# A change to a kernel

A Trainium2 kernel in raw Bass. Each change is traced through the code before it is run; then its result is given, and at the end why.

## The inputs

The reference program's inputs, by name, type and shape:

~~~text
L0_attn_hidden_states: float32 [1, 1024, 512]
L0_attn_qkv_w: float32 [12288, 512]
L0_attn_out_w: float32 [512, 4096]
L0_attn_gate_w: float32 [4096, 512]
L0_attn_norm_w: float32 [4096]
L0_ffn_w1: float32 [1376, 512]
L0_ffn_w3: float32 [1376, 512]
L0_ffn_w2: float32 [512, 1376]
L0_ffn_lora_A1: float32 [16, 512]
L0_ffn_lora_B1: float32 [1376, 16]
L0_ffn_lora_A3: float32 [16, 512]
L0_ffn_lora_B3: float32 [1376, 16]
L0_ffn_lora_A2: float32 [16, 1376]
L0_ffn_lora_B2: float32 [512, 16]
L1_attn_w_qkv: float32 [1536, 512]
L1_attn_q_ln_w: float32 [512]
L1_attn_q_ln_b: float32 [512]
L1_attn_k_ln_w: float32 [512]
L1_attn_k_ln_b: float32 [512]
L1_attn_w_out: float32 [512, 512]
L1_ffn_inter_w: float32 [512, 2048]
L1_ffn_inter_b: float32 [2048]
L1_ffn_output_w: float32 [2048, 512]
L1_ffn_output_b: float32 [512]
~~~

## The kernel

This version passes the check below. Parts that the changes do not touch are left out, as marked.

~~~python
import concourse.bass as bass
from concourse import mybir
from contextlib import ExitStack
F32 = mybir.dt.float32
F32R = mybir.dt.float32r
BF16 = mybir.dt.bfloat16
ALU = mybir.AluOpType
ACT = mybir.ActivationFunctionType
AX = mybir.AxisListType
P = 128
T = 1024
NT = T // P
D = 512
KT = D // P
BANK = 512
# ... lines 16 to 24 left out
LR = 96
LORA_SCALE = 2.0
H1, DH1 = 32, 16
CLIP = 8.0
F1 = 2048
NF1 = F1 // P
def split_hi(engine, hi, src):
    return engine.tensor_scalar(hi, src, 1.0, 0.0, ALU.mult, ALU.add)
# ... lines 33 to 60 left out
        nc.vector.tensor_tensor(b["xh_l"][:, :, t * P:(t + 1) * P],
                                b["ps"][:, t, :].rearrange("p (k q) -> p k q", k=KT),
                                b["xh_h"][:, :, t * P:(t + 1) * P], ALU.subtract).then_inc(s("ln_lo"), 1)
# ... lines 64 to 72 left out
    nc.gpsimd.tensor_scalar(b["shift"][:, one], b["meanvar"][:, t, 0:1], b["rstd"][:, one], -1.0, ALU.mult, ALU.mult
                            ).then_inc(s("ln_shift"), 1)
# ... lines 75 to 91 left out
            last = nc.tensor.transpose(b["ps"][:, t, k * P:(k + 1) * P], b["xn"][:, t % 2, k * P:(k + 1) * P],
                                       b["ident"][:, :])
        last.then_inc(s("ln_transposed"), 1)
def mm3(nc, out, w_hi, w_lo, x_hi, x_lo, start, stop):
    nc.tensor.matmul(out, w_hi, x_hi, start=start, stop=False)
    nc.tensor.matmul(out, w_hi, x_lo, start=False, stop=False)
    return nc.tensor.matmul(out, w_lo, x_hi, start=False, stop=stop)
def stage_attention0(nc, top, x_dram, wqkgv, wout, cst_dram, normw_dram):
    ctx = ExitStack()
    with ctx:
        def sb(name, shape, dt=F32):
            return ctx.enter_context(nc.sbuf_tensor(f"a0_{name}", shape, dt))
        s = Sems(nc, ctx, "a0")
        ps = ctx.enter_context(nc.psum_tensor("a0_ps", [P, 8, BANK], F32))
# ... lines 106 to 109 left out
        xh_h, xh_l = sb("xh_h", [P, KT, T], F32R), sb("xh_l", [P, KT, T], F32R)
        raw = sb("raw", [P, W4 + 512])
        w_h, w_l = sb("w_h", [P, G4, W4], F32R), sb("w_l", [P, G4, W4], F32R)
# ... lines 113 to 117 left out
        qT, kT, qdT = sb("qT", [P, T]), sb("kT", [P, T]), sb("qdT", [P, T])
# ... lines 119 to 132 left out
        ident = top["ident"]
        heads_of = lambda ap: ap.rearrange("p (c q) -> p c q", c=NC)
        block = ctx.enter_context(nc.Block())
        PROJ = [0, 7, 10, 13]
        Q_UNIT, K_UNIT, G_UNIT = [0, 1, 0, 1], [1, 0, 1, 0], [0, 1, 0, 1]
        @block.sync
        def _(sp):
# ... lines 140 to 174 left out
        def _(pool):
# ... lines 176 to 225 left out
        def _(act):
# ... lines 227 to 259 left out
        def _(dve):
# ... lines 261 to 346 left out
        def _(pe):
# ... lines 348 to 407 left out
            def score(n, first):
                pe.wait_ge(s("k_ready"), n + 1)
                if not first:
                    pe.wait_ge(s("state_done"), n)
                for c in range(NC):
                    q = slice(c * P, (c + 1) * P)
                    last = nc.tensor.transpose(TU[:, q], kT[:, q], ident[:, :])
                last.then_inc(s("keys_turned"), 1)
                if not first:
                    pe.wait_ge(s("gated"), n)
                for c in range(NC):
                    q = slice(c * P, (c + 1) * P)
                    last = nc.tensor.matmul(SC[:, q], kT[:, q], qT[:, q], start=True, stop=True)
                last.then_inc(s("scores_done"), 1)
# ... lines 422 to 478 left out
def stage_ffn0(nc, top, w1_dram, w3_dram, w2_dram, lora_a_dram, lora_b2_dram):
    ctx = ExitStack()
    with ctx:
        def sb(name, shape, dt=F32):
            return ctx.enter_context(nc.sbuf_tensor(f"f0_{name}", shape, dt))
        s = Sems(nc, ctx, "f0")
        ps = ctx.enter_context(nc.psum_tensor("f0_ps", [P, 8, BANK], F32))
        H1, H3, DELTA, OUT = ps[:, 0, :], ps[:, 1, :], ps[:, 2, :], 4
        xh_h, xh_l = sb("xh_h", [P, KT, T], F32R), sb("xh_l", [P, KT, T], F32R)
        WC = 512 + P
        raw = {w: sb(f"raw{w}", [P, WC]) for w in (1, 3, 2)}
        w_h = {w: sb(f"w{w}_h", [P, WC], F32R) for w in (1, 3, 2)}
        w_l = {w: sb(f"w{w}_l", [P, 512], F32R) for w in (1, 3, 2)}
# ... lines 492 to 496 left out
        low = sb("low", [LR, 2, T])
# ... lines 498 to 503 left out
        block = ctx.enter_context(nc.Block())
# ... lines 505 to 507 left out
        w_dram = {1: w1_dram, 3: w3_dram, 2: w2_dram}
        FREED = {1: "w1_split", 3: "w3_split", 2: "w2_merged"}
        @block.sync
        def _(sp):
# ... lines 512 to 523 left out
        def _(pool):
# ... lines 525 to 571 left out
            def turn(step):
                split_a2(step)
                split(1, step + 1)
                split_w2(step)
                split(3, step + 1)
# ... lines 577 to 582 left out
        def _(act):
# ... lines 584 to 596 left out
        def _(dve):
# ... lines 598 to 632 left out
        def _(pe):
# ... lines 634 to 683 left out
                    step(f + n0, half, False, False)
            out(False, True, 2 * NF0)
def stage_attention1(nc, top, a):
    ctx = ExitStack()
# ... lines 688 to 700 stand in the diff
            return ctx.enter_context(nc.sbuf_tensor(f"a1q_{name}", shape, dt))
        s = Sems(nc, ctx, "a1q")
        ps = ctx.enter_context(nc.psum_tensor("a1q_ps", [P, 8, BANK], F32))
# ... lines 704 to 720 stand in the diff
            for c in range(3):
                if c:
# ... lines 723 to 730 stand in the diff
                pool.wait_ge(s("raw_in"), 16 * c + 16)
                for k in tiles:
                    w = slice(k * D, (k + 1) * D)
                    split_hi(nc.gpsimd, w_h[:, c % 2, w], raw[:, w]).then_inc(s("w_hi"), 1)
# ... lines 735 to 737 left out
            def moments(m):
                r = slice(m % R, m % R + 1)
                pool.wait_ge(s("stats"), m + 1)
                nc.gpsimd.tensor_scalar(ve[:, r], mv[:, m % R, 1:2], 1.0, EPS, ALU.mult, ALU.add).then_inc(s("ve"), 1)
                pool.wait_ge(s("ve"), m + 1)
                nc.gpsimd.tensor_tensor(rs[:, r], ve[:, r], top["neg_half"][:, 0:1], ALU.pow).then_inc(s("rs"), 1)
# ... lines 744 to 812 stand in the diff
                    ln_tensor(nc, pe, s, b, (FIRST,))
                pe.wait_ge(s("w_split"), k + 1)
                for m in range(FIRST):
                    if k == 0:
                        pe.wait_ge(s("ln_lo"), m + 1)
                    part(m, k)
            for m in range(FIRST, 3 * NT):
# ... lines 820 to 832 stand in the diff
PAIRS = H1 // 2
# ... lines 834 to 900 stand in the diff
            return ctx.enter_context(nc.sbuf_tensor(f"a1h_{name}", shape, dt))
        s = Sems(nc, ctx, "a1h")
        ps = ctx.enter_context(nc.psum_tensor("a1h_ps", [P, 8, BANK], F32))
        S = [ps[:, 2 * i:2 * i + 2, :] for i in range(2)]
        M = [ps[:, 4 + i, :] for i in range(3)]
# ... lines 906 to 919 stand in the diff
        osb = [sb(f"osb{i}", [P, BANK]) for i in range(2)]
# ... lines 921 to 1000 stand in the diff
                width = STEPS[n][2]
                skip = max(0, 2 * P - width)
                nc.scalar.activation(pr[n % SLOTS][:, 2 * i:2 * i + 2, 0:width], S[at % 2][:, :, skip:skip + width],
                                     ACT.Exp, scale=0.25).then_inc(s("score_taken"), 1)
            def take_output(g, half):
                act.wait_ge(s("values_done"), NS * g + (4, NS)[half])
                if g:
                    act.wait_ge(s("max_made"), MAX_AT[("out", g - 1, half)] + 1)
                nc.scalar.copy(osb[half][:, :], O).then_inc(s("o_taken"), 1)
# ... lines 1010 to 1029 stand in the diff
            nc.vector.memset(O, 0.0).then_inc(s("o_clear"), 1)
# ... lines 1031 to 1043 stand in the diff
                        out=masked[:, at % 3, 0:width], in0=M[at % 3][:, 0:width], in1=mask[:, BANK - width:],
                        scale=-1.0, scalar=BIG, op0=ALU.add, op1=ALU.min, accum_out=to).then_inc(s("max_taken"), 1)
                else:
                    nc.vector.tensor_reduce(to, M[at % 3][:, 0:width], AX.X, ALU.max, negate=True
                                            ).then_inc(s("max_taken"), 1)
                if k == NP - 1:
                    dve.wait_ge(s("max_taken"), at + 1)
                    nc.vector.tensor_tensor(mx[p % 2][:, :].rearrange("p (h t) -> p h t", h=2), mx2[p % 2][:, :, :, 0],
                                            mx2[p % 2][:, :, :, 1], ALU.min).then_inc(s("combined"), 1)
            def max_row(p):
                at = MAX_AT[("row", p)]
                dve.wait_ge(s("max_made"), at + 1)
                if p >= 2:
                    dve.wait_ge(s(f"max_in{(p - 2) % SETS}"), 32 * ((p - 2) // SETS + 1))
                nc.vector.tensor_copy(crow[p % 2][:, :], M[at % 3][0:2 * NT, 0:P]).then_inc(s("max_taken"), 1)
            def output(g, half):
                at = MAX_AT[("out", g, half)]
                dve.wait_ge(s("max_made"), at + 1)
                rows = M[at % 3].rearrange("p (t h d) -> p t h d", t=4, h=4)
                if g or half:
                    dve.wait_ge(s("max_taken"), MAX_AT[("out", g, 0) if half else ("out", g - 1, 1)] + 1)
                nc.vector.reciprocal(rsum[:, :, :, :], rows[:, :, :, DH1:V1]).then_inc(s("rsum_ready"), 1)
# ... lines 1066 to 1069 left out
                                        ).then_inc(s("max_taken"), 1)
            def pieces(p, k0, k1):
                for k in range(k0, k1 if p < PAIRS else k0):
                    maximum(p, k)
            pieces(0, 0, NP)
# ... lines 1075 to 1122 stand in the diff
                for h in range(2):
                    rows = slice(ROWS * h, ROWS * (h + 1))
                    last = nc.tensor.matmul(out[:, h, 0:w], KTs[p % SETS][rows, kt * P:(kt + 1) * P],
                                            QT[p % SETS][rows, q0 + width - w:q0 + width], start=True,
                                            stop=not (steepest and kt * P == q0))
                if steepest and kt * P == q0:
                    if n == 0:
                        pe.wait_ge(s("later_ready"), 2)
                    for h in range(2):
                        last = nc.tensor.matmul(out[:, h, w - width:w - width + P], identb[:, :], laterb[:, :],
                                                start=False, stop=True)
                last.then_inc(s("score_made"), 1)
# ... lines 1135 to 1141 stand in the diff
                w = max(width, 2 * P)
                nc.tensor.matmul(out[:, 0:w], QT[p % SETS][rows, t * P:(t + 1) * P],
                                 KTs[p % SETS][rows, c * BANK:c * BANK + w], start=True, stop=True
                                 ).then_inc(s("max_made"), 1)
            def max_row(p):
                at = MAX_AT[("row", p)]
                pe.wait_ge(s("combined"), p + 1)
                out = max_bank(at)
# ... lines 1150 to 1169 stand in the diff
                                            stop=n == 3 or n == NS - 1, tile_position=(0, 32 * j))
                last.then_inc(s("values_done"), 1)
            def pieces(p, k0, k1):
                for k in range(k0, k1 if p < PAIRS else k0):
                    piece(p, k)
# ... lines 1175 to 1218 stand in the diff
            output(QUADS - 1, 1)
def attention1_out(nc, top, attn, w_dram):
    ctx = ExitStack()
    with ctx:
        def sb(name, shape, dt=F32):
            return ctx.enter_context(nc.sbuf_tensor(f"a1o_{name}", shape, dt))
        s = Sems(nc, ctx, "a1o")
        ps = ctx.enter_context(nc.psum_tensor("a1o_ps", [P, 8, BANK], F32))
        t_h, t_l = sb("t_h", [P, KT, T], F32R), sb("t_l", [P, KT, T], F32R)
        raw = sb("raw", [P, KT * D])
        w_h, w_l = sb("w_h", [P, KT * D], F32R), sb("w_l", [P, KT * D], F32R)
        x = top["x"]
        block = ctx.enter_context(nc.Block())
        bank = lambda t: ps[:, t, :].rearrange("p (k q) -> p k q", k=KT)
        @block.sync
        def _(sp):
            for k in range(KT):
                w = slice(k * D, (k + 1) * D)
                sp.dma_start(raw[:, w], w_dram[:, w]).then_inc(s(f"raw_in{k}"), 16)
        @block.gpsimd
        def _(pool):
            for k in range(KT):
                w = slice(k * D, (k + 1) * D)
                pool.wait_ge(s(f"raw_in{k}"), 16)
                split_hi(nc.gpsimd, w_h[:, w], raw[:, w]).then_inc(s("w_hi"), 1)
                pool.wait_ge(s("w_hi"), k + 1)
                nc.gpsimd.tensor_tensor(w_l[:, w], raw[:, w], w_h[:, w], ALU.subtract).then_inc(s("w_split"), 1)
        @block.scalar
        def _(act):
            for t in range(NT):
                act.wait_ge(s("turned"), t + 1)
                nc.scalar.copy(t_h[:, :, t * P:(t + 1) * P], bank(t)).then_inc(s("hi"), 1)
        @block.vector
        def _(dve):
            for t in range(NT):
                dve.wait_ge(s("hi"), t + 1)
                nc.vector.tensor_tensor(t_l[:, :, t * P:(t + 1) * P], bank(t), t_h[:, :, t * P:(t + 1) * P],
                                        ALU.subtract).then_inc(s("lo"), 1)
            for t in range(NT):
                dve.wait_ge(s("out_done"), t + 1)
                nc.vector.tensor_tensor(x[:, t, :], x[:, t, :], ps[:, t, :], ALU.add).then_inc(s("added"), 1)
            dve.wait_ge(s("added"), NT)
        @block.tensor
        def _(pe):
# ... lines 1263 to 1267 left out
            def part(t, k):
                q, w = slice(t * P, (t + 1) * P), slice(k * D, (k + 1) * D)
                return mm3(nc, ps[:, t, :], t_h[:, k, q], t_l[:, k, q], w_h[:, w], w_l[:, w], k == 0, k == KT - 1)
# ... lines 1271 to 1280 left out
def stage_ffn1(nc, top, w1_dram, w2_dram, b1_dram, b2_dram, out_dram):
    ctx = ExitStack()
    with ctx:
        def sb(name, shape, dt=F32):
            return ctx.enter_context(nc.sbuf_tensor(f"f1_{name}", shape, dt))
        s = Sems(nc, ctx, "f1")
        ps = ctx.enter_context(nc.psum_tensor("f1_ps", [P, 8, BANK], F32))
        OUT = 4
        xh_h, xh_l = sb("xh_h", [P, KT, T], F32R), sb("xh_l", [P, KT, T], F32R)
        raw = {w: sb(f"raw{w}", [P, 2, 512]) for w in (1, 2)}
        w_h = {w: sb(f"w{w}_h", [P, 2, 512], F32R) for w in (1, 2)}
        w_l = {w: sb(f"w{w}_l", [P, 2, 512], F32R) for w in (1, 2)}
# ... lines 1293 to 1298 left out
        block = ctx.enter_context(nc.Block())
        w_dram = {1: w1_dram, 2: w2_dram}
        PAIRS = NF1 // 2
        @block.sync
        def _(sp):
# ... lines 1304 to 1321 left out
        def _(pool):
# ... lines 1323 to 1348 left out
        def _(act):
# ... lines 1350 to 1364 left out
        def _(dve):
# ... lines 1366 to 1386 left out
        def _(pe):
# ... lines 1388 to 1407 left out
            for half in range(2):
# ... lines 1409 to 1417 left out
                else:
                    ln_tensor(nc, pe, s, b, range(6, NT))
                    pe.wait_ge(s("ln_lo"), NT)
# ... lines 1421 to 1426 left out
def program(nc, a, out):
    ctx = ExitStack()
    with ctx:
        def sb(name, shape, dt=F32):
            return ctx.enter_context(nc.sbuf_tensor(name, shape, dt))
        top = {
# ... lines 1433 to 1441 left out
def decays():
    import numpy as np
    base = 1.0 / 2.0 ** (8.0 / H0)
# ... lines 1445 to 1447 left out
    for h in range(H0):
# ... lines 1449 to 1452 left out
        c[h, :, 2 * P + 1] = np.exp(-slope[h] * P)
    return c.astype(np.float32).reshape(NG, G4, P, CST)
def alibi():
    import numpy as np
# ... lines 1457 to 1473 stand in the diff
    qkv = f["L0_attn_qkv_w"].reshape(NG, G4, 3, DH0, KT, P)
    gate = f["L0_attn_gate_w"].reshape(NG, G4, DH0, KT, P)
    across = lambda w: w.transpose(0, 1, 4, 3, 2).reshape(NG, G4, P, 512)
    v = qkv[:, :, 2].transpose(0, 3, 4, 1, 2).reshape(NG, KT, P, 512)
# ... lines 1478 to 1480 left out
        for at in (0, 32, 64):
# ... lines 1482 to 1486 left out
        return np.concatenate([t, lb], axis=-1)
# ... lines 1488 to 1490 left out
    return {
        "f0_w1": hidden_tiles(f["L0_ffn_w1"], f["L0_ffn_lora_B1"]),
        "f0_w3": hidden_tiles(f["L0_ffn_w3"], f["L0_ffn_lora_B3"]),
        "f0_w2": np.concatenate([w2, a2], axis=-1),
# ... lines 1495 to 1501 stand in the diff
        "f1_w2": f["L1_ffn_output_w"].reshape(NF1, P, D),
        "f1_b1": f["L1_ffn_inter_b"].reshape(NF1, P).T,
        "f1_b2": f["L1_ffn_output_b"].reshape(1, D),
        "x_in": f["L0_attn_hidden_states"].reshape(T, D),
# ... lines 1506 to 1524 left out
~~~

## The check

Each version is built for the chip and then run in the instruction-level simulator with its race detector on. The run must end, and the outputs must be finite and agree with the reference within bounds. A version can fail by a data race, a semaphore race, a deadlock, NaN or inf, wrong values, a read of memory that it has not written, or a refusal by the build. The simulator fills memory that was never written with NaN and refuses most reads of bytes that still belong to an earlier tile. The race detector takes semaphore waits and drains, with what follows from them, as order. Queue order serves between TensorE's matmuls and transposes, except in the row-tile case below; on another engine it does not order a compute instruction's write after an earlier compute instruction's read, whatever the distance. It also counts as data races, when nothing orders them, two engines on one PSUM bank and 32-partition quadrant, reads included; two matmuls from different row tiles of one tiling mode into one bank and quadrant; and two Pool instructions in which different Q7 cores both read or both write the same 16 partitions, the cores being counted from each operand's start partition. A wait on an engine's compute instruction covers its earlier compute instructions. Most reads of SBUF or PSUM bytes last written under another tensor's name are refused, padding included.

## Change 1, to the kernel above

~~~diff
--- before.py
+++ after.py
@@ -688,13 +688,15 @@
     with ctx:
         def sb(name, shape, dt=F32):
             return ctx.enter_context(nc.sbuf_tensor(f"a1_{name}", shape, dt))
-        q1, k1 = sb("q1", [P, NT, D]), sb("k1", [P, NT, D])
+        turned = {n: sb(n, [P, KT, T], F32R) for n in ("q_h", "q_l", "k_h", "k_l")}
         v1 = sb("v1", [P, NT, H1, DH1 + 1])
-        attention1_qkv(nc, top, q1, k1, v1, a["a1_wqkv"], a["a1_ln"])
+        attention1_qkv(nc, top, turned, v1, a["a1_wqkv"], a["a1_ln"])
         attn = sb("attn", [P, NT, D])
-        attention1_heads(nc, top, q1, k1, v1, attn, a)
+        attention1_heads(nc, top, turned, v1, attn, a)
         attention1_out(nc, top, attn, a["a1_wout"])
-def attention1_qkv(nc, top, q1, k1, v1, w_dram, ln_dram):
+TURNS = [(m, 8 * c + 4 * half, b) for c, half, m in ((0, 0, 7), (0, 1, 10), (1, 0, 14), (1, 1, 18)) for b in range(KT)]
+TURNS = [(m + b // 2, first, b) for m, first, b in TURNS]
+def attention1_qkv(nc, top, turned, v1, w_dram, ln_dram):
     ctx = ExitStack()
     with ctx:
         def sb(name, shape, dt=F32):
@@ -704,17 +706,23 @@
         xh_h, xh_l = sb("xh_h", [P, KT, T], F32R), sb("xh_l", [P, KT, T], F32R)
         raw = sb("raw", [P, KT * D])
         w_h, w_l = sb("w_h", [P, 2, KT * D], F32R), sb("w_l", [P, 2, KT * D], F32R)
-        wb = sb("wb", [P, 4, D])
-        R = 4
+        wb = sb("wb", [P, 4, KT])
+        R = 8
         FIRST = 3
+        PROJ = 6
         cl = sb("cl", [P, R, D])
+        full = sb("full", [P, 2, BANK])
         st, mv = sb("st", [P, R, 6]), sb("mv", [P, R, 2])
         ve, rs, sh = sb("ve", [P, R]), sb("rs", [P, R]), sb("sh", [P, R])
         b = dict(top, ps=ps, xh_h=xh_h, xh_l=xh_l, xn=sb("xn", [P, 2, D]))
         block = ctx.enter_context(nc.Block())
         QK = 2 * NT
-        def whole(m):
-            return (q1, k1)[m // NT][:, m % NT, :]
+        def units(m):
+            return [u for u, (at, _, _) in enumerate(TURNS) if at == m]
+        def target(u, part):
+            _, first, feature = TURNS[u]
+            c, t = first // NT, first % NT
+            return turned["qk"[c] + part][:, feature, t * P:t * P + BANK]
         by_head = lambda ap: ap.rearrange("p (h d) -> p h d", h=H1)
         @block.sync
         def _(sp):
@@ -723,8 +731,7 @@
                     sp.wait_ge(s("w_split"), KT * c)
                 sp.dma_start(raw[:, :], w_dram[c]).then_inc(s("raw_in"), 16)
                 if c == 0:
-                    for i in range(4):
-                        sp.dma_start(wb[:, i, :], ln_dram[i:i + 1, :].to_broadcast([P, D])).then_inc(s("wb_in"), 16)
+                    sp.dma_start(wb[:, :, :], ln_dram).then_inc(s("wb_in"), 16)
         @block.gpsimd
         def _(pool):
             def split(c, tiles=range(KT)):
@@ -744,69 +751,95 @@
                 pool.wait_ge(s("rs"), m + 1)
                 nc.gpsimd.tensor_scalar(sh[:, r], mv[:, m % R, 0:1], rs[:, r], -1.0, ALU.mult, ALU.mult
                                         ).then_inc(s("sh"), 1)
-            def scale(m):
-                pool.wait_ge(s("normed"), m + 1)
-                nc.gpsimd.tensor_tensor(cl[:, m % R, :], cl[:, m % R, :], wb[:, 2 * (m // NT), :], ALU.mult
-                                        ).then_inc(s("scaled"), 1)
+            def low(u):
+                pool.wait_ge(s("full"), u + 1)
+                nc.gpsimd.tensor_tensor(target(u, "_l"), full[:, u % 2, :], target(u, "_h"), ALU.subtract
+                                        ).then_inc(s("turned_lo"), 1)
             for t in range(NT):
                 ln_gpsimd(nc, pool, s, b, t)
                 if FIRST - 1 <= t < FIRST - 1 + KT:
                     split(0, (t - FIRST + 1,))
             split(1)
-            pool.wait_ge(s("wb_in"), 64)
-            for m in range(QK + 1):
-                if m < QK:
-                    moments(m)
-                if m >= 1:
-                    scale(m - 1)
-                if m == 3:
+            for m in range(QK):
+                moments(m)
+                for u in units(m):
+                    low(u)
+                if m == 8:
                     pool.wait_ge(s("proj_done"), NT)
                     split(2)
+            for m in range(QK, 3 * NT):
+                for u in units(m):
+                    low(u)
         @block.scalar
         def _(act):
             ln_scalar(nc, act, s, b)
-            for m in range(QK):
-                r = m % R
-                act.wait_ge(s("sh"), m + 1)
-                nc.scalar.activation(cl[:, r, :], cl[:, r, :], ACT.Identity, bias=sh[:, r:r + 1],
-                                     scale=rs[:, r:r + 1]).then_inc(s("normed"), 1)
+            def high(u):
+                _, first, feature = TURNS[u]
+                c = first // NT
+                act.wait_ge(s("turned"), u + 1)
+                if u == 0:
+                    act.wait_ge(s("wb_in"), 16)
+                nc.scalar.activation(target(u, "_h"), ps[:, PROJ + u % 2, :], ACT.Identity,
+                                     bias=wb[:, 2 * c + 1, feature:feature + 1], scale=wb[:, 2 * c, feature:feature + 1]
+                                     ).then_inc(s("turned_hi"), 1)
+            for m in range(3 * NT):
+                for u in units(m):
+                    high(u)
+                if m < QK:
+                    r = m % R
+                    act.wait_ge(s("sh"), m + 1)
+                    nc.scalar.activation(cl[:, r, :], cl[:, r, :], ACT.Identity, bias=sh[:, r:r + 1],
+                                         scale=rs[:, r:r + 1]).then_inc(s("normed"), 1)
         @block.vector
         def _(dve):
             nc.vector.memset(v1[:, :, :, DH1:DH1 + 1], 1.0).then_inc(s("ones"), 1)
             ln_vector(nc, dve, s, b)
-            dve.wait_ge(s("wb_in"), 64)
-            def shift(m):
-                dve.wait_ge(s("scaled"), m + 1)
-                nc.vector.tensor_tensor(whole(m), cl[:, m % R, :], wb[:, 2 * (m // NT) + 1, :], ALU.add
-                                        ).then_inc(s("shifted"), 1)
+            def whole(u):
+                _, first, feature = TURNS[u]
+                c = first // NT
+                dve.wait_ge(s("turned_hi"), u + 1)
+                if u >= 2:
+                    dve.wait_ge(s("turned_lo"), u - 1)
+                nc.vector.tensor_scalar(full[:, u % 2, :], ps[:, PROJ + u % 2, :], wb[:, 2 * c, feature:feature + 1],
+                                        wb[:, 2 * c + 1, feature:feature + 1], ALU.mult, ALU.add
+                                        ).then_inc(s("full"), 1)
             for m in range(3 * NT):
                 r = m % R
                 dve.wait_ge(s("proj_done"), m + 1)
                 if m < QK:
                     if m >= R:
-                        dve.wait_ge(s("shifted"), m - R + 1)
-                    nc.vector.tensor_scalar(cl[:, r, :], ps[:, m % 8, :], CLIP, -CLIP, ALU.min, ALU.max
+                        dve.wait_ge(s("turned"), sum(first < m - R + 1 for _, first, _ in TURNS))
+                    nc.vector.tensor_scalar(cl[:, r, :], ps[:, m % PROJ, :], CLIP, -CLIP, ALU.min, ALU.max
                                             ).then_inc(s("clipped"), 1)
                     dve.wait_ge(s("clipped"), m + 1)
                     nc.vector.bn_stats(st[:, r, :], cl[:, r, :]).then_inc(s("st"), 1)
                     dve.wait_ge(s("st"), m + 1)
                     nc.vector.bn_aggr(mv[:, r, :], st[:, r, :]).then_inc(s("stats"), 1)
                 else:
-                    nc.vector.tensor_scalar(v1[:, m % NT, :, 0:DH1], by_head(ps[:, m % 8, :]), CLIP, -CLIP,
+                    nc.vector.tensor_scalar(v1[:, m % NT, :, 0:DH1], by_head(ps[:, m % PROJ, :]), CLIP, -CLIP,
                                             ALU.min, ALU.max).then_inc(s("clipped"), 1)
-                if 2 <= m < QK + 2:
-                    shift(m - 2)
-            dve.wait_ge(s("shifted"), QK)
+                for u in units(m):
+                    whole(u)
             dve.wait_ge(s("clipped"), 3 * NT)
             dve.wait_ge(s("ones"), 1)
         @block.tensor
         def _(pe):
             def part(m, k):
                 c, t, w = m // NT, slice((m % NT) * P, (m % NT + 1) * P), slice(k * D, (k + 1) * D)
-                last = mm3(nc, ps[:, m % 8, :], xh_h[:, k, t], xh_l[:, k, t], w_h[:, c % 2, w], w_l[:, c % 2, w],
+                last = mm3(nc, ps[:, m % PROJ, :], xh_h[:, k, t], xh_l[:, k, t], w_h[:, c % 2, w], w_l[:, c % 2, w],
                            k == 0, k == KT - 1)
                 if k == KT - 1:
                     last.then_inc(s("proj_done"), 1)
+            def turn(u):
+                _, first, feature = TURNS[u]
+                pe.wait_ge(s("normed"), first + 4)
+                if u >= 2:
+                    pe.wait_ge(s("full"), u - 1)
+                for i in range(4):
+                    last = nc.tensor.transpose(ps[:, PROJ + u % 2, i * P:(i + 1) * P],
+                                               cl[:, (first + i) % R, feature * P:(feature + 1) * P],
+                                               top["ident"][:, :])
+                last.then_inc(s("turned"), 1)
             ln_tensor(nc, pe, s, b, range(FIRST))
             for k in range(KT):
                 if k == KT - 1:
@@ -820,13 +853,16 @@
                 if m < NT:
                     ln_tensor(nc, pe, s, b, range(m + 1, min(m + 2, NT)))
                     pe.wait_ge(s("ln_lo"), m + 1)
-                else:
+                if m >= NT:
                     pe.wait_ge(s("w_split"), KT * (m // NT + 1))
-                    pe.wait_ge(s("clipped"), m - 7)
+                if m >= PROJ:
+                    pe.wait_ge(s("clipped"), m - PROJ + 1)
                 for k in range(KT):
                     part(m, k)
+                for u in units(m):
+                    turn(u)
 AUG = 16
-MAXROW = 4
+MAXROW = 2
 ROWS = AUG + 3 * DH1
 BIG = 1e30
 QUADS = H1 // 4
@@ -834,67 +870,60 @@
 STEPS = [(kt, kt * P, BANK - kt * P) for kt in range(4)]
 STEPS += [(kt, max(BANK, kt * P), T - max(BANK, kt * P)) for kt in range(NT)]
 NS = len(STEPS)
-PIECES = [(t, 0, (t + 1) * P, True) for t in range(4)]
-for _t in range(4, NT):
-    PIECES += [(_t, 0, BANK, False), (_t, 1, (_t - 3) * P, True)]
+PIECES = [(4, 0, BANK, False), (0, 0, P, True), (5, 0, BANK, False), (4, 1, P, True),
+          (6, 0, BANK, False), (1, 0, 2 * P, True), (7, 0, BANK, False), (5, 1, 2 * P, True),
+          (3, 0, BANK, True), (2, 0, 3 * P, True), (7, 1, BANK, True), (6, 1, 3 * P, True)]
 PIECES = [(h, *piece) for piece in PIECES for h in range(2)]
 NP = len(PIECES)
+AHEAD = 8
 def counted():
-    score_at, max_at = {}, {}
-    def score(*item):
-        score_at[item] = len(score_at)
-    def turned(p):
-        if p < PAIRS:
-            score("k", p)
-            score("q", p)
+    at = {}
+    def count(*item):
+        at[item] = len(at)
     def pieces(p, k0, k1):
         for k in range(k0, k1 if p < PAIRS else k0):
-            max_at[(p, k)] = len(max_at)
-    def other(*item):
-        max_at[item] = len(max_at)
-    for p in range(3):
-        turned(p)
+            count(p, k)
     pieces(0, 0, NP)
     pieces(1, 0, 2)
-    other("row", 0)
+    count("row", 0)
     pieces(1, 2, NP)
+    pieces(2, 0, 2)
+    count("row", 1)
+    pieces(2, 2, AHEAD)
     for g in range(QUADS):
-        for n in range(NS):
-            score(g, n, 0)
-            if n == 0:
-                turned(2 * g + 3)
-            score(g, n, 1)
-            if n == 7:
-                turned(2 * g + 4)
         p, q = 2 * g + 2, 2 * g + 3
-        pieces(p, 0, 2)
-        other("row", 2 * g + 1)
-        pieces(p, 2, 18)
+        pieces(p, AHEAD, 16)
         if g:
-            other("out", g - 1, 1)
-        pieces(p, 18, NP)
+            count("out", g - 1, 1)
+        pieces(p, 16, NP)
         pieces(q, 0, 2)
         if p < PAIRS:
-            other("row", p)
-        pieces(q, 2, 10)
-        other("out", g, 0)
-        pieces(q, 10, NP)
-    other("out", QUADS - 1, 1)
-    return score_at, max_at
-SCORE_AT, MAX_AT = counted()
+            count("row", p)
+        pieces(q, 2, 8)
+        count("out", g, 0)
+        pieces(q, 8, NP)
+        pieces(q + 1, 0, 2)
+        if q < PAIRS:
+            count("row", q)
+        pieces(q + 1, 2, AHEAD)
+    count("out", QUADS - 1, 1)
+    return at
+MAX_AT = counted()
 def paced(g):
-    first = MAX_AT[("row", 2 * g + 1)] - (2 if g < QUADS - 1 else 0)
-    last = MAX_AT[("row", 2 * g + 3)] - 2 if g < QUADS - 2 else MAX_AT[("row", 2 * g + 3)] if g < QUADS - 1 else len(MAX_AT) - 1
-    worth = [PIECES[i[1]][3] + 80 if isinstance(i[0], int) else 300 for i in list(MAX_AT)[first:last]]
-    marks = [sum(worth[:i]) / sum(worth) for i in range(len(worth))]
-    length = 2 * sum(2 * n + 100 for _, _, n in STEPS)
-    upto, now = [], 1500
+    if g == QUADS - 1:
+        return [0] * 2 + [1] * 9 + [2] * 13
+    items = list(MAX_AT)
+    first = MAX_AT[(2 * g + 2, AHEAD)]
+    last = MAX_AT[(2 * g + 4, AHEAD)] if g < QUADS - 2 else MAX_AT[("row", 2 * g + 3)] + 1
+    worth = [PIECES[i[1]][3] + 70 if isinstance(i[0], int) else 350 for i in items[first:last]]
+    length = sum(2 * n + 100 for _, _, n in STEPS) * 2
+    upto, now = [], 0
     for _, _, n in STEPS:
         for _ in range(2):
             now += 2 * n + 100
-            upto.append(sum(m * length < now for m in marks))
-    return upto[:-1] + [len(marks)]
-def attention1_heads(nc, top, q1, k1, v1, attn, a):
+            upto.append(sum(sum(worth[:i]) * length < now * sum(worth) for i in range(len(worth))))
+    return upto
+def attention1_heads(nc, top, turned, v1, attn, a):
     ctx = ExitStack()
     with ctx:
         def sb(name, shape, dt=F32):
@@ -906,14 +935,15 @@
         O = ps[:, 7, :]
         V1 = DH1 + 1
         SETS, SLOTS = 5, 4
-        qs, ks = [[sb(f"{n}s{i}", [P, NT, 2, ROWS]) for i in range(2)] for n in ("q", "k")]
         QT, KTs = [[sb(f"{n}T{i}", [P, T], F32R) for i in range(SETS)] for n in ("Q", "K")]
         pr = [sb(f"pr{i}", [P, 4, BANK]) for i in range(SLOTS)]
-        steep = sb("steep", [P, H1, 4])
+        kslope, qslope = sb("kslope", [2 * H1, T], F32R), sb("qslope", [P, T], F32R)
+        KBASE, QBASE = 3 * H1, 3 * H1 + AUG
+        raw = [attn[:, 2 * i:2 * i + 2, :].rearrange("p t d -> p (t d)") for i in range(2)]
         mask = sb("mask", [P, BANK])
         later = sb("later", [P, P])
         identb, laterb = sb("identb", [P, P], BF16), sb("laterb", [P, P], BF16)
-        masked = sb("masked", [P, 3, BANK])
+        masked = sb("masked", [P, 3, BANK], BF16)
         mx2 = [sb(f"mx2_{i}", [P, 2, NT, 2]) for i in range(2)]
         mx = [sb(f"mx{i}", [P, 2 * NT]) for i in range(2)]
         crow = [sb(f"crow{i}", [2 * NT, P], F32R) for i in range(2)]
@@ -921,80 +951,74 @@
         rsum = sb("rsum", [P, 4, 4, 1])
         ident = top["ident"]
         block = ctx.enter_context(nc.Block())
-        last_tile = lambda g: (12 * g + 4, 12 * g + 12)
-        def taken(g, half):
-            return 2 * g + half + 1
+        def score_at(g, n, i):
+            return 2 * NS * g + 2 * n + i
         @block.sync
         def _(sp):
-            for i in range(2):
-                sp.dma_start(qs[i][:, :, :, 0:AUG], a["a1_q_aug"]).then_inc(s(f"aug_in{i}"), 16)
-                sp.dma_start(ks[i][:, :, :, 0:AUG], a["a1_k_aug"]).then_inc(s(f"aug_in{i}"), 16)
-                if i == 0:
-                    sp.dma_start(steep[:, :, :], a["a1_steep"]).then_inc(s("steep_in"), 16)
-            sp.dma_start(mask[:, :], a["a1_mask"]).then_inc(s("mask_in"), 16)
-            sp.dma_start(later[:, :], a["a1_later"]).then_inc(s("later_in"), 16)
-            for p in range(PAIRS):
+            def stack(p):
+                if p >= PAIRS:
+                    return
+                if p >= SETS:
+                    g, i = divmod(p - SETS, 2)
+                    sp.wait_ge(s("score_made"), score_at(g, NS - 1, i) + 1)
+                    sp.wait_ge(s("max_made"), MAX_AT[(p - SETS, NP - 1)] + 1)
+                landed = s(f"stack_in{p % SETS}")
+                for h in range(2):
+                    kT, qT = KTs[p % SETS].bitcast(F32), QT[p % SETS].bitcast(F32)
+                    block, first = divmod((2 * p + h) * DH1, P)
+                    rows = slice(first, first + DH1)
+                    at = [ROWS * h + AUG + n * DH1 for n in range(4)]
+                    for n, (k, q) in enumerate((("k_h", "q_h"), ("k_l", "q_h"), ("k_h", "q_l"))):
+                        sp.dma_start(kT[at[n]:at[n + 1], :], turned[k].bitcast(F32)[rows, block, :]).then_inc(landed, 16)
+                        sp.dma_start(qT[at[n]:at[n + 1], :], turned[q].bitcast(F32)[rows, block, :]).then_inc(landed, 16)
+                    if p == 0 and h == 0:
+                        sp.wait_ge(s("slopes_round"), 2)
+                    e, r = 2 * p + h, ROWS * h
+                    if p < SETS:
+                        sp.dma_start(kT[r:r + AUG, :], qslope.bitcast(F32)[KBASE:KBASE + AUG, :]).then_inc(s("base_in"), 16)
+                        sp.dma_start(qT[r:r + AUG, :], qslope.bitcast(F32)[QBASE:QBASE + AUG, :]).then_inc(s("base_in"), 16)
+                        sp.wait_ge(s("base_in"), 32 * e + 32)
+                    sp.dma_start(kT[r + 3:r + 5, :], kslope.bitcast(F32)[2 * e:2 * e + 2, :]).then_inc(landed, 16)
+                    sp.dma_start(qT[r:r + 3, :], qslope.bitcast(F32)[3 * e:3 * e + 3, :]).then_inc(landed, 16)
+            def max_row(p):
                 sp.wait_ge(s("max_taken"), MAX_AT[("row", p)] + 1)
                 for h in range(2):
                     row = ROWS * h + MAXROW
                     sp.dma_start(QT[p % SETS][row:row + 1, :].bitcast(F32).rearrange("o (t q) -> o t q", t=NT),
                                  crow[p % 2][NT * h:NT * h + NT, :].bitcast(F32)).then_inc(s(f"max_in{p % SETS}"), 16)
+            sp.dma_start(raw[0][:, :], a["a1_qslope"]).then_inc(s("slope_in"), 16)
+            sp.dma_start(raw[1][0:2 * H1, :], a["a1_kslope"]).then_inc(s("slope_in"), 16)
+            stack(0)
+            sp.dma_start(mask[:, :], a["a1_mask"]).then_inc(s("mask_in"), 16)
+            sp.dma_start(later[:, :], a["a1_later"]).then_inc(s("later_in"), 16)
+            for p in range(1, SETS):
+                stack(p)
+            max_row(0)
+            max_row(1)
+            for g in range(QUADS - 1):
+                max_row(2 * g + 2)
+                stack(2 * g + 5)
+                max_row(2 * g + 3)
+                stack(2 * g + 6)
         @block.gpsimd
         def _(pool):
-            def gather(p):
-                i = p % 2
-                if p >= 2:
-                    pool.wait_ge(s("score_made"), SCORE_AT[("q", p - 2)] + 1)
-                else:
-                    pool.wait_ge(s(f"aug_in{i}"), 32)
-                cols = slice(p * 2 * DH1, (p + 1) * 2 * DH1)
-                q = q1[:, :, cols].rearrange("p t (h d) -> p t h d", h=2)
-                k = k1[:, :, cols].rearrange("p t (h d) -> p t h d", h=2)
-                part = lambda tile, n: tile[i][:, :, :, AUG + n * DH1:AUG + (n + 1) * DH1]
-                split_hi(nc.gpsimd, part(ks, 0).bitcast(F32R), k).then_inc(s("k_hi"), 1)
-                split_hi(nc.gpsimd, part(ks, 2).bitcast(F32R), k).then_inc(s("gathered"), 1)
-                split_hi(nc.gpsimd, part(qs, 0).bitcast(F32R), q).then_inc(s("q_hi"), 1)
-                split_hi(nc.gpsimd, part(qs, 1).bitcast(F32R), q).then_inc(s("gathered"), 1)
-                heads = slice(2 * p, 2 * p + 2)
-                if p == 0:
-                    pool.wait_ge(s("steep_in"), 16)
-                for n in range(2):
-                    nc.gpsimd.tensor_copy(ks[i][:, :, :, 2 * n + 1], steep[:, None, heads, 2 + n].to_broadcast([P, NT, 2])
-                                          ).then_inc(s("gathered"), 1)
-                    nc.gpsimd.tensor_copy(qs[i][:, :, :, 2 * n], steep[:, None, heads, n].to_broadcast([P, NT, 2])
-                                          ).then_inc(s("gathered"), 1)
-                pool.wait_ge(s("k_hi"), p + 1)
-                nc.gpsimd.tensor_tensor(part(ks, 1), k, part(ks, 0), ALU.subtract).then_inc(s("gathered"), 1)
-                pool.wait_ge(s("q_hi"), p + 1)
-                nc.gpsimd.tensor_tensor(part(qs, 2), q, part(qs, 0), ALU.subtract).then_inc(s("gathered"), 1)
             def select(g, n, i):
-                pool.wait_ge(s("score_taken"), SCORE_AT[(g, n, i)] + 1)
+                pool.wait_ge(s("score_taken"), score_at(g, n, i) + 1)
                 tri = pr[n % SLOTS][:, 2 * i:2 * i + 2, 0:P]
                 nc.gpsimd.affine_select(tri, tri, [[0, 2], [1, P]], ALU.is_ge, 0.0, base=0, channel_multiplier=-1
                                         ).then_inc(s("selected"), 1)
-            for p in range(4):
-                gather(p)
+            pool.wait_ge(s("slope_in"), 32)
+            split_hi(nc.gpsimd, qslope[:, :], raw[0]).then_inc(s("slopes_round"), 1)
+            split_hi(nc.gpsimd, kslope[:, :], raw[1][0:2 * H1, :]).then_inc(s("slopes_round"), 1)
+            pool.wait_ge(s("slopes_round"), 2)
             for g in range(QUADS):
-                for n in range(4):
-                    for i in range(2):
-                        select(g, n, i)
-                for p in (2 * g + 4, 2 * g + 5):
-                    if p < PAIRS:
-                        gather(p)
-                for n in range(8, NS):
+                for n in (0, 1, 2, 3, 8, 9, 10, 11):
                     for i in range(2):
                         select(g, n, i)
         @block.scalar
         def _(act):
-            def turned(p):
-                if p < PAIRS:
-                    for kind, tiles in (("k", KTs), ("q", QT)):
-                        at = SCORE_AT[(kind, p)]
-                        act.wait_ge(s("score_made"), at + 1)
-                        nc.scalar.copy(tiles[p % SETS][:, :], S[at % 2].rearrange("p a b -> p (a b)")
-                                       ).then_inc(s("score_taken"), 1)
             def exp(g, n, i):
-                at = SCORE_AT[(g, n, i)]
+                at = score_at(g, n, i)
                 act.wait_ge(s("score_made"), at + 1)
                 if NS * g + n >= SLOTS:
                     act.wait_ge(s("values_done"), NS * g + n - SLOTS + 1)
@@ -1010,20 +1034,14 @@
             nc.scalar.copy(identb[:, :], ident[:, :]).then_inc(s("later_ready"), 1)
             act.wait_ge(s("later_in"), 16)
             nc.scalar.copy(laterb[:, :], later[:, :]).then_inc(s("later_ready"), 1)
-            for p in range(3):
-                turned(p)
             for g in range(QUADS):
                 for n in range(NS):
                     exp(g, n, 0)
-                    if n == 0:
-                        turned(2 * g + 3)
-                    exp(g, n, 1)
                     if n == 1 and g:
                         take_output(g - 1, 1)
                     if n == 5:
                         take_output(g, 0)
-                    if n == 7:
-                        turned(2 * g + 4)
+                    exp(g, n, 1)
             take_output(QUADS - 1, 1)
         @block.vector
         def _(dve):
@@ -1031,13 +1049,14 @@
             for i in range(2):
                 nc.vector.memset(mx2[i][:, :, :, :], BIG).then_inc(s("mx2_clear"), 1)
             dve.wait_ge(s("mx2_clear"), 2)
-            dve.wait_ge(s("mask_in"), 16)
             def maximum(p, k):
                 at = MAX_AT[(p, k)]
                 h, t, c, width, diagonal = PIECES[k]
                 dve.wait_ge(s("max_made"), at + 1)
                 if k == 0 and p >= 2:
                     dve.wait_ge(s("combined"), p - 1)
+                if k == 0 and p == 0:
+                    dve.wait_ge(s("mask_in"), 16)
                 to = mx2[p % 2][:, h, t, c:c + 1]
                 if diagonal:
                     nc.vector.tensor_tensor_reduce(
@@ -1075,48 +1094,41 @@
             pieces(1, 0, 2)
             max_row(0)
             pieces(1, 2, NP)
+            pieces(2, 0, 2)
+            max_row(1)
+            pieces(2, 2, AHEAD)
             for g in range(QUADS):
                 p, q = 2 * g + 2, 2 * g + 3
-                pieces(p, 0, 2)
-                max_row(2 * g + 1)
-                pieces(p, 2, 18)
+                pieces(p, AHEAD, 16)
                 if g:
                     output(g - 1, 1)
-                pieces(p, 18, NP)
+                pieces(p, 16, NP)
                 pieces(q, 0, 2)
                 if p < PAIRS:
                     max_row(p)
-                pieces(q, 2, 10)
+                pieces(q, 2, 8)
                 output(g, 0)
-                pieces(q, 10, NP)
+                pieces(q, 8, NP)
+                pieces(q + 1, 0, 2)
+                if q < PAIRS:
+                    max_row(q)
+                pieces(q + 1, 2, AHEAD)
             output(QUADS - 1, 1)
         @block.tensor
         def _(pe):
             pe.wait_ge(s("o_clear"), 1)
-            def score_slot(at):
-                if at >= 2:
-                    pe.wait_ge(s("score_taken"), at - 1)
-                return S[at % 2]
             def max_bank(at):
                 if at >= 3:
                     pe.wait_ge(s("max_taken"), at - 2)
                 return M[at % 3]
-            def turn(p):
-                if p >= PAIRS:
-                    return
-                pe.wait_ge(s("gathered"), 8 * p + 8)
-                for kind, src in (("k", ks), ("q", qs)):
-                    out = score_slot(SCORE_AT[(kind, p)])
-                    for t in range(NT):
-                        last = nc.tensor.transpose(out[:, t // 4, (t % 4) * P:(t % 4 + 1) * P],
-                                                   src[p % 2][:, t, :, :].rearrange("p h c -> p (h c)"), ident[:, :])
-                    last.then_inc(s("score_made"), 1)
             def score(g, n, i):
                 p = 2 * g + i
                 if n == 0:
                     pe.wait_ge(s(f"max_in{p % SETS}"), 32 * (p // SETS + 1))
-                at = SCORE_AT[(g, n, i)]
-                out = score_slot(at)
+                at = score_at(g, n, i)
+                if at >= 2:
+                    pe.wait_ge(s("score_taken"), at - 1)
+                out = S[at % 2]
                 kt, q0, width = STEPS[n]
                 w = max(width, 2 * P)
                 steepest = g == 0
@@ -1135,7 +1147,7 @@
             def piece(p, k):
                 at = MAX_AT[(p, k)]
                 if k == 0:
-                    pe.wait_ge(s("score_taken"), SCORE_AT[("q", p)] + 1)
+                    pe.wait_ge(s(f"stack_in{p % SETS}"), 256 * (p // SETS + 1))
                 out = max_bank(at)
                 h, t, c, width, _ = PIECES[k]
                 rows = slice(ROWS * h, ROWS * (h + 1))
@@ -1150,20 +1162,20 @@
                 nc.tensor.transpose(out[0:2 * NT, 0:P], mx[p % 2][:, :], ident[:, :]).then_inc(s("max_made"), 1)
             def output(g, half):
                 at = MAX_AT[("out", g, half)]
-                pe.wait_ge(s("o_taken"), taken(g, half))
+                pe.wait_ge(s("o_taken"), 2 * g + half + 1)
                 out = max_bank(at)
                 for t in range(4):
                     last = nc.tensor.transpose(out[:, t * P:(t + 1) * P], osb[half][:, t * P:(t + 1) * P], ident[:, :])
                 last.then_inc(s("max_made"), 1)
             def values(g, n):
                 kt, q0, width = STEPS[n]
-                pe.wait_ge(s("score_taken"), SCORE_AT[(g, n, 1)] + 1)
+                pe.wait_ge(s("score_taken"), score_at(g, n, 1) + 1)
                 if n < 4 or n >= 8:
                     pe.wait_ge(s("selected"), 16 * g + 2 * (n if n < 4 else n - 4) + 2)
                 if n == 4:
-                    pe.wait_ge(s("o_taken"), taken(g, 0))
+                    pe.wait_ge(s("o_taken"), 2 * g + 1)
                 elif n == 0 and g:
-                    pe.wait_ge(s("o_taken"), taken(g - 1, 1))
+                    pe.wait_ge(s("o_taken"), 2 * g)
                 for j in range(4):
                     last = nc.tensor.matmul(O[32 * j:32 * j + V1, BANK - width:BANK], v1[:, kt, 4 * g + j, :],
                                             pr[n % SLOTS][:, j, 0:width], start=kt == 0,
@@ -1175,44 +1187,44 @@
                     yield
             def maxima(g):
                 p, q = 2 * g + 2, 2 * g + 3
-                yield from pieces(p, 0, 2)
-                yield max_row(2 * g + 1)
-                yield from pieces(p, 2, 18)
+                yield from pieces(p, AHEAD, 16)
                 if g:
                     yield output(g - 1, 1)
-                yield from pieces(p, 18, NP)
+                yield from pieces(p, 16, NP)
                 yield from pieces(q, 0, 2)
                 if p < PAIRS:
                     yield max_row(p)
-                yield from pieces(q, 2, 10)
+                yield from pieces(q, 2, 8)
                 yield output(g, 0)
-                yield from pieces(q, 10, NP)
-            turn(0)
-            turn(1)
+                yield from pieces(q, 8, NP)
+                yield from pieces(q + 1, 0, 2)
+                if q < PAIRS:
+                    yield max_row(q)
+                yield from pieces(q + 1, 2, AHEAD)
             for k in range(NP):
                 piece(0, k)
             piece(1, 0)
             piece(1, 1)
             max_row(0)
-            turn(2)
             for k in range(2, NP):
                 piece(1, k)
+            piece(2, 0)
+            piece(2, 1)
+            max_row(1)
+            for k in range(2, AHEAD):
+                piece(2, k)
             for g in range(QUADS):
                 made, strand = 0, maxima(g)
                 for u, upto in enumerate(paced(g)):
                     n, i = u // 2, u % 2
                     score(g, n, i)
-                    if u == 0:
-                        turn(2 * g + 3)
-                    for _ in range(upto - made):
-                        next(strand)
-                    made = upto
                     if i == 0 and n >= 2:
                         values(g, n - 2)
                     elif i == 0 and g:
                         values(g - 1, NS - 2 + n)
-                    if u == 15:
-                        turn(2 * g + 4)
+                    for _ in range(upto - made):
+                        next(strand)
+                    made = upto
                 assert next(strand, "over") == "over"
             for n in (NS - 2, NS - 1):
                 values(QUADS - 1, n)
@@ -1457,17 +1469,18 @@
     slopes = (1.0 / 2.0 ** (np.arange(1, H1 + 1) * (8.0 / H1))).astype(np.float32)
     hi = (slopes.view(np.uint32) & np.uint32(0xFFFFF000)).view(np.float32)
     lo = slopes - hi
-    steep = np.stack([4 * hi, 4 * lo, -4 * hi, -4 * lo], axis=-1)
-    n, t = np.arange(P), np.arange(NT)
-    q_aug, k_aug = np.zeros((2, P, NT, 2, AUG), np.float32)
-    q_aug[..., 1] = q_aug[..., 3] = (P * t)[None, :, None]
-    k_aug[..., 0] = k_aug[..., 2] = (P * t[None, :] + n[:, None])[:, :, None]
-    k_aug[..., MAXROW] = 1.0
+    pos = np.arange(T, dtype=np.float32)
+    steep = np.repeat(np.stack([4 * hi, 4 * lo, 0 * hi], axis=1).reshape(3 * H1, 1), T, axis=1)
+    base = np.zeros((2, AUG, T), np.float32)
+    base[0, 0], base[0, 1], base[0, MAXROW] = pos, pos, 1.0
+    base[1, 3], base[1, 4] = pos // P * P, pos // P * P
+    n = np.arange(P)
     mask = np.zeros((P, BANK), np.float32)
     mask[:, BANK - P:] = np.where(n[None, :] > n[:, None], -BIG, 0.0)
-    return {"a1_q_aug": q_aug, "a1_k_aug": k_aug, "a1_mask": mask,
-            "a1_later": np.where(n[:, None] > n[None, :], -BIG, 0.0).astype(np.float32),
-            "a1_steep": np.broadcast_to(steep.astype(np.float32)[None], (P, H1, 4))}
+    return {"a1_qslope": np.concatenate([steep, base.reshape(2 * AUG, T)]).astype(np.float32),
+            "a1_kslope": np.repeat(np.stack([-4 * hi, -4 * lo], axis=1).reshape(2 * H1, 1), T, axis=1).astype(np.float32),
+            "a1_mask": mask,
+            "a1_later": np.where(n[:, None] > n[None, :], -BIG, 0.0).astype(np.float32)}
 def arrange(inputs):
     import numpy as np
     f = {k: np.asarray(v) for k, v in inputs.items()}
@@ -1495,7 +1508,7 @@
         "f0_lora_a": np.stack(lora_a, axis=1),
         "f0_lora_b2": stacked(f["L0_ffn_lora_B2"].T, LR),
         "a1_wqkv": f["L1_attn_w_qkv"].T.reshape(KT, P, 3, D).transpose(2, 1, 0, 3).reshape(3, P, KT * D),
-        "a1_ln": np.stack([f[f"L1_attn_{n}"] for n in ("q_ln_w", "q_ln_b", "k_ln_w", "k_ln_b")]),
+        "a1_ln": np.stack([f[f"L1_attn_{n}"].reshape(KT, P).T for n in ("q_ln_w", "q_ln_b", "k_ln_w", "k_ln_b")], axis=1),
         "a1_wout": f["L1_attn_w_out"].T.reshape(KT, P, D).transpose(1, 0, 2).reshape(P, KT * D),
         **alibi(),
         "f1_w1": f["L1_ffn_inter_w"].reshape(KT, P, NF1, P).transpose(2, 1, 0, 3).reshape(NF1, P, 512),
~~~

### Trace

1. The diff, in order:
- `stage_attention1`: `q1`, `k1` become four F32R tiles `turned`.
- qkv: `TURNS`; projections use banks 0 to 5; turns use banks 6 and 7; `R = 8`; `full` has 2 slots; semaphores `turned`, `turned_hi`, `full`, `turned_lo`; `wb` shrinks to [P, 4, KT].
- `MAXROW = 2`, reordered `PIECES`, `AHEAD = 8`, new `counted` and `paced`.
- Heads: `qs`, `ks`, `steep` and gather go; DMA `stack` fills `QT`/`KTs`; `kslope`, `qslope`; `raw` lies in `attn`; `masked` is BF16.
- ACT, DVE and PE lose `turned`/`turn`; a quad's maxima now include `row q` and eight pieces of the next pair.
- `alibi` and `a1_ln` give matching layouts.

2. `TURNS` by hand: u 0..3 at m 7,7,8,8 (first 0); u 4..7 at 10,10,11,11 (first 4); u 8..11 at 14,14,15,15 (first 8); u 12..15 at 18,18,19,19 (first 12). Features are 0..3 each time.

3. Does a turn hit a bank still used by LN? LN tile 7 uses bank 7 and is issued at m=6. `turn(0)` comes at m=7, behind `pe.wait_ge(s("ln_lo"), m + 1)`, value 8. Part 6 goes to bank 0 behind `clipped` >= 1, after DVE's whole `ln_vector`. Closed.

4. Do the turns deadlock? PE m=8: `turn(3)` needs `full` >= 2. `whole(1)` at DVE m=7 needs `turned_hi` 2, from turns 0 and 1. DVE m=8 then waits `turned` >= 4, which PE gives after part 8. DVE m=12 waits 8; `turn(7)` at PE m=11 needs `full` 6, from `whole(5)` at DVE m=10. DVE m=15 needs `turned` 8, and PE m=15 turns need `full` up to 10, from m=14. At m=18, `normed` 16 needs only m=15. On Pool, `low(0)` and `low(1)` precede `moments(8)`, and `whole(2)` needs `turned_lo` 1. No cycle.

5. Are slots overwritten early? `cl[0]` is rewritten at m=8 after the four turns of tiles 0..3. That wait implies `normed` 4, thus `sh`, `stats` and the old reads of `mv`, `ve`, `rs`. `full[u%2]` waits for `turned_lo` u-1. Bank 6 is rewritten at u=2 after `full` 1, and `whole` had itself waited for `turned_hi`, so the ACT and DVE reads never overlap. `wb` on DVE follows ACT's `wb_in` wait through `turned_hi`. `w_h[:, 0]` is rewritten after `proj_done` 8.

6. Nobody waits for `turned_lo` 16 before SP reads `q_l` and `k_l` in the next block. Is that unordered? The heads block's DVE ends with `output(QUADS - 1, 1)`, which writes `attn`, with no wait after it, and the following block of `attention1_out` consumes `attn`. A block end therefore orders engine work in the version that passes, and the Pool write is the same kind of access. The remaining DMAs all have waiters. Closed on the printed structure.

7. Space in heads, bytes: turned 65536, v1 17408, attn 16384, QT/KTs 40960, pr 32768, slopes 8192, mask 2048, later 512, bf16 pair 512, masked 3072, mx2 256, mx 128, crow 1024, osb 4096, rsum 64: 192960. With `x` 16384 and `ident` 512: 209856. The Trainium skill's SBUF page gives about 208 KiB usable. The roughly 3000 left must hold the small tiles in `top`; its lines are left out, but the visible ones (`rstd`, `shift`, `meanvar`, `neg_half`) are small. The qkv stage is about 177 KiB plus the same top, which is less.

8. `stack`: per head 6 part DMAs and 2 slope DMAs on `landed`, 16 each: 128, so 256 per pair. `piece` waits 256*(p//5+1). Base rows precede slope rows through `base_in` 32e+32, e=0..9. For p>=5 the wait covers the last score and last piece of p-5. Rows 0..63 per head are all written: base 16, then 48. K has pos, pos, 1, -4hi, -4lo; Q has 4hi, 4lo, 0/max, tile base twice. The products match the old ones. Row 2 is zeroed by each stack before the pieces and set by `max_row` after them.

9. SP order against PE: in quad g, `max_row(2g+2)`, then `stack(2g+5)` waiting for score (g,11,0), then `max_row(2g+3)`. Scores of g+1 need both max rows, and both become available by the end of quad g. Pieces of 2g+4 inside quad g need `stack(2g+4)`, issued in loop g-1 after score (g-1,11,1). At the last, `stack(17)` returns at once. No cycle.

10. `paced`: middle quad total worth 23192, length 20832. `output(g-1,1)` starts at 3632, so it needs now > 3262; now is 3116 at u=2 and 3984 at u=3. `values(g-1,11)` was issued at u=2, and ACT takes the output after exp (g,1,0). `output(g,0)` starts at 11596, exactly half; now at u=11 is 10416, equal and not greater, so it goes at u=12. For g=0 it goes at u=11, after `values(0,3)` at u=10; ACT takes after exp (0,5,0). For g=7 the list has 24 entries and the outputs go at u=2 and u=11, both after their values. The strand counts match the slices (g=6 ends at row 15 inclusive), so the assert holds.

11. `counted` against DVE and PE: prologue and quads have the same sequence, including `row` 1 after two pieces of pair 2. `mx2[p%2]` is guarded by `combined` p-1, `mask` by the wait at piece 0. `crow` waits for `max_in` of p-2.

12. `raw` in `attn`: written by DMA under that name, read by Pool after `slope_in` 32. DVE's later writes follow through `slopes_round`, stack DMAs, PE. Pool's splits start at partition 0 on both operands, so cores match.

13. `masked` in BF16: SBUF, never read; `accum_out` stays fp32 in `mx2`. Even a rounded maximum only shifts a softmax row that is normalised later. 1e30 fits BF16. The handle's `bitcast(F32)` keeps the DMA cast-free; the skill ties casting DMAs to GpSimd, and none casts here.

14. Forecast: no step leaves a fault. The riskiest new access is `stack` overwriting a `QT`/`KTs` set, closed by `score_made` and `max_made` before it and the 256-count after it. Residual risk lies in the SBUF margin and in builder checks on the BF16 output.

Verdict before the run: it passes the check (chance of passing: 80 in 100).

### Result

The version passed the check.

## Why change 1 passed

A near version failed with a data race:

~~~text
PsumBankConflict: PSUM bank conflict (core 0): DVE READ(a1q_ps) and the earlier Activation READ(a1q_ps) both use PSUM bank 6, partitions 0-31, and nothing orders them: the earlier instruction is Activation instruction #240 and engine DVE is only synchronized with Activation instructions through #236.
Prior Instruction I-3797 : ACT Activation wait:S[a1q_wb_in]>=16 out=[dt.float32r@a1_q_h_set:[[4096, 128], [1, 512]]] in=[dt.float32@a1q_ps_set+3072:[[4096, 128], [1, 512]], dt.float32@a1q_wb_set+4:[[16, 128], [1, 1]], dt.float32@a1q_wb_set:[[16, 128], [1, 1]], 0] func=ActivationFunctionType.Identity  update:S[a1q_turned_hi]++1
[cut]
~~~

From that version to this one:

~~~diff
--- before.py
+++ after.py
@@ -753,5 +753,4 @@
                                         ).then_inc(s("sh"), 1)
             def low(u):
-                pool.wait_ge(s("turned_hi"), u + 1)
                 pool.wait_ge(s("full"), u + 1)
                 nc.gpsimd.tensor_tensor(target(u, "_l"), full[:, u % 2, :], target(u, "_h"), ALU.subtract
@@ -799,7 +798,5 @@
                 _, first, feature = TURNS[u]
                 c = first // NT
-                dve.wait_ge(s("turned"), u + 1)
-                if u == 0:
-                    dve.wait_ge(s("wb_in"), 16)
+                dve.wait_ge(s("turned_hi"), u + 1)
                 if u >= 2:
                     dve.wait_ge(s("turned_lo"), u - 1)
@@ -838,5 +835,4 @@
                 pe.wait_ge(s("normed"), first + 4)
                 if u >= 2:
-                    pe.wait_ge(s("turned_hi"), u - 1)
                     pe.wait_ge(s("full"), u - 1)
                 for i in range(4):
@@ -864,6 +860,4 @@
                 for k in range(KT):
                     part(m, k)
-                if m == NT - 1:
-                    pe.wait_ge(s("ln_lo"), NT)
                 for u in units(m):
                     turn(u)
~~~

The easiest place to break is the shared read of a turned bank. `high(u)` on ScalarE and `whole(u)` on VectorE both read `ps[:, PROJ + u % 2, :]`. The check counts two engines on one PSUM bank and quadrant as a race, reads included. The Trainium skill's PSUM page says the same of the chip: a ScalarE read with a VectorE read collides.

In this version `whole(u)` starts with `dve.wait_ge(s("turned_hi"), u + 1)`, so ScalarE's read has completed first. PE refills the bank only after `pe.wait_ge(s("full"), u - 1)`. That count follows the VectorE read, and through it the ScalarE read, so the next `high` on that bank cannot overlap either.

The near version had `dve.wait_ge(s("turned"), u + 1)` instead. PE's increment then released both readers at once. The message names bank 6 and I-3797, an Activation that waits for `a1q_wb_in` >= 16, reads `a1q_ps` at +3072 (6 * 512) and updates `a1q_turned_hi`. With bias at `wb` +4 and scale at +0 it is `high(0)`. The DVE instruction is not printed; it is likely `whole(0)`.

The new wait also carries the order on `wb`: `high(0)` waited for `wb_in` before it raised `turned_hi`, so the separate VectorE wait can go.

The trace in hindsight. The forecast was right. Step 5 decided it: "`whole` had itself waited for `turned_hi`, so the ACT and DVE reads never overlap", the very pair in the near version's message.

Step 1 is false in "ACT, DVE and PE lose `turned`/`turn`": in the heads block only ACT loses `turned(p)` and PE loses `turn(p)`; DVE had neither.

Step 7's sum recounts to 192960 and 209856 bytes, but rested on left-out lines of `top`; the result settles that it fits. Step 6 inferred that a block end orders the last Pool writes; `turned_lo` is waited for only up to 14 of 16, and the pass settles this for the checker. The pass also settles step 14's doubt about builder checks on the BF16 output `masked`.

To carry over. When a change gives two engines a read of the same PSUM bank, check that the second reader waits for the first reader's increment, not merely for the producer's, and that the refill waits for the last reader.
